# A change to a kernel

A Trainium2 kernel in raw Bass. Each change is traced through the code before it is run; then its result is given, and at the end why.

## The inputs

From the reference program:

~~~python
kernel_name = 'mk_seq_preln_d1_jaxref_r8_7ce3b1'
~~~

The reference program's inputs, by name, type and shape:

~~~text
L0_attn_x: float32 [4, 1024, 128]
L0_attn_Wqkv: float32 [128, 384]
L0_attn_Wout: float32 [128, 128]
L0_ffn_group_centroids: float32 [8, 128]
L0_ffn_expert_centroids: float32 [32, 128]
L0_ffn_bias: float32 [32]
L0_ffn_wg: float32 [32, 128, 256]
L0_ffn_wu: float32 [32, 128, 256]
L0_ffn_wd: float32 [32, 256, 128]
L0_ffn_sg: float32 [128, 256]
L0_ffn_su: float32 [128, 256]
L0_ffn_sd: float32 [256, 128]
~~~

## The kernel

This version passes the check below. Parts that the changes do not touch are left out, as marked.

~~~python
from collections import namedtuple
from contextlib import ExitStack
import concourse.bass as bass
from concourse import mybir
F32 = mybir.dt.float32
F32R = mybir.dt.float32r
BF16 = mybir.dt.bfloat16
U32 = mybir.dt.uint32
ALU = mybir.AluOpType
ACT = mybir.ActivationFunctionType
AX = mybir.AxisListType
P = 128
H, DH, WIN = 16, 8, 64
# ... lines 14 to 21 left out
PW = 2 * P
NX = 4
NU = PW // P * H // 4
NEG = -1e30
NE, NGR, TOPG, TOPK = 32, 8, 4, 4
EPG = NE // NGR
FF = 256
EPS = 1e-5
Tile = namedtuple("Tile", "n half b")
def tile_of(half, b):
    return Tile(2 * half + b, half, b)
def constants(N, T):
    import numpy as np
    cap = max(1, int(N / NE * TOPK * 1.25))
# ... lines 36 to 45 left out
    fields = {
# ... lines 47 to 56 left out
        "pair": ((p[:, None, None] * (N // P) + np.arange(N // P)[None, :, None]) * TOPK + np.arange(TOPK)).reshape(P, -1),
# ... lines 58 to 60 left out
    at, where = 0, {}
# ... lines 62 to 65 left out
def block_kernel(nc, x, w_qkv, w_out, group_c, expert_c, bias, w_g, w_u, w_d, s_g, s_u, s_d, const, out, where, cap):
    BT, T, D = x.shape
    N = BT * T
    NT = N // P
    NP = N // PW
    NSLOT = NE * cap
    ST = cap // P
    ROW = D + 2
    OOB = float(1 << 20)
# ... lines 75 to 81 stand in the diff
    def group_of(n):
        return [g for g, (first, last) in enumerate(GROUPS) if first <= 2 * n < last][0]
    NB = 3
    NZERO = 8
    FILL_ROWS = (0, 52, 103, P)
    NFILL = 4
    assert all(n * ST >= PW * k for k, n in enumerate(FILL_ROWS[:3])) and cap <= 3 * PW
    assert D == P and cap % P == 0 and NT % 2 == 0 and H * DH == D and T % PW == 0 and T // PW == NX
# ... lines 90 to 92 left out
    pairs_d = nc.dram_tensor("pair_results", [N * TOPK, D], F32, kind="Internal").ap()
    q_d = nc.dram_tensor("rotated_queries", [NP, NPART, DH, NS, NG * PW], BF16, kind="Internal").ap()
    k_d = nc.dram_tensor("rotated_keys", [NP, NPART, DH, NS, NG * (WIN + PW)], BF16, kind="Internal").ap()
    slots_v = slots_d.rearrange("(e p j) c -> e p (j c)", p=P, j=ST)
    pairs_v = pairs_d.rearrange("(p t k) d -> t p (k d)", p=P, k=TOPK)
    with ExitStack() as ctx:
# ... lines 99 to 103 left out
        bank = [bank_pairs[i // 2][:, i % 2] for i in range(8)]
        x_all = sb("x_all", [P, NT, D])
        xT_all = sb("xT_all", [P, WIN + N])
        xfT_all = xT_all[:, WIN:WIN + N]
# ... lines 108 to 114 left out
        wqkv = sb("wqkv", [P, 3 * D])
        wp = sb("wp", [P, 2, D])
        wsw = sb("wsw", [P, 2, D])
        wout = sb("wout", [P, D])
# ... lines 119 to 125 left out
        cent = sb("cent", [NGR + NE, D])
        cent_sq = sb("cent_sq", [NGR + NE, D])
# ... lines 128 to 132 left out
        st1 = sb("st1", [P, NT, 6])
        st2 = sb("st2", [P, 2, 6])
        mv1 = sb("mv1", [P, NT, 2])
        mv2 = sb("mv2", [P, 2, 2, 2])
        ve1 = sb("ve1", [P, NT])
        pn = sb("pn", [P, NT])
        off1 = sb("off1", [P, NT])
# ... lines 140 to 143 left out
        xn = sb("xn", [P, 2, D])
# ... lines 145 to 154 left out
        on = sb("on", [P, 2, D])
# ... lines 156 to 177 left out
        sgw = sb("sgw", [P, FF])
        suw = sb("suw", [P, FF])
        sdw = sb("sdw", [P, 2, D])
        wgu = sb("wgu", [P, 2, 2, FF])
        wdn = sb("wdn", [P, 2, 2, D])
        fill = sb("fill", [P, ST, ROW])
        zero = sb("zero", [P, TOPK * D])
        xg = sb("xg", [P, 2, ST, ROW])
        ypair = sb("ypair", [P, 2, ST, 2])
        yidx = sb("yidx", [P, 2, ST], U32)
        with ExitStack() as attention_only:
            qS = sb("qS", [P, NX, NG, PW], BF16, attention_only)
            kS = sb("kS", [P, NX, NG, WIN + PW], BF16, attention_only)
            pt = sb("pt", [P, NU, 512], F32, attention_only)
# ... lines 192 to 195 left out
        sact = sb("sact", [P, 2, 2, 512])
        yout = sb("yout", [P, 2, ST, D])
        rload = sb("rload", [P, NR, TOPK, D])
        results = [rload[:, 2 * c:2 * c + 2] for c in range(NR // 2)]
        names = """const_loaded tab_loaded x_first x_next x_loaded wqkv_loaded attn_w_loaded w_loaded cent_loaded fill_done zero_done
        zeroed cent_sum cent_len cent_unit centT_done centT_evac casts pick_cast fills swapped strip_fill strip_pen key_lead
        st1_done mv1_done ve1_ready n_pow off1_ready xn_ready xnT_done xnT_evac proj_done rope_c rope_s rope_sum split_hi split_rest split_mid split_lo
        qk_written v_done v_evac v_prev vals_zero p1_scores p1_reduced negm mT_done mT_evac
        p2_scores exp_done pv_done pv_evac pvT_done recip onorm oT_done oT_evac wout_done x1_ready ln2 powers_set w_pow off2_ready unit_ready xf_ready xf_copied
        xfT_done xfT_evac router_done sc_ready route gate_exp gate_done sel_ready acc_ready pos_done
        pos_read slots slot_ready sh_gu sh_act sh_mul sh_down sh_added
        xgT_done xgT_hi xgT_lo wgu_hi wgu_lo gu_done h_act h_mul down_done y_evac ypair_ready yidx_ready half_sum comb_step stored""".split()
        S = namedtuple("Semaphores", names)(*[sem(n) for n in names])
# ... lines 209 to 216 left out
        def wait(eng, s, value):
            if not (isinstance(value, int) and value < 1):
                eng.wait_ge(s, value)
        def hold(eng):
            eng.nop(nofuse=True)
        def attention_steps(step):
            for tau in range(-1, NP + 6):
                step(*[tau - k if 0 <= tau - k < NP else None for k in (-1, 0, 2, 3, 4, 5, 6)])
        def lagged_steps(eng, step, count, ahead):
            FIRST = 3
            LAST = FIRST + (count - 1 - FIRST) // 2 * 2
            lags = range(-1 if ahead else 0, 2)
            def straight(n):
                step(*[tile_of((n - k) // 2, (n - k) % 2) if 0 <= n - k < count else None for k in lags])
            for n in range(-1 if ahead else 0, FIRST):
                straight(n)
            with eng.Fori(0, (LAST - FIRST) // 2) as i:
                for c in range(2):
# ... lines 235 to 244 stand in the diff
            sp.dma_start(x_all[:, 0:4, :], x_v[:, 0:4, :]).then_inc(S.x_first, 16)
            sp.dma_start(cst[:, :], const[:, 0:TAB]).then_inc(S.const_loaded, 16)
            sp.dma_start(x_all[:, 4:12, :], x_v[:, 4:12, :]).then_inc(S.x_next, 16)
            sp.dma_start(tabs[:, :, :], const[:, TAB:TAB + 2 * T].rearrange("p (w t) -> p w t", w=2))\
              .then_inc(S.tab_loaded, 16)
            sp.wait_ge(S.wqkv_loaded, 16)
            sp.dma_start(x_all[:, 12:NT, :], x_v[:, 12:NT, :]).then_inc(S.x_loaded, 16)
            def load_wgu(e, c):
# ... lines 253 to 258 left out
            def zero_pairs():
                per = NT // NZERO
                for i in range(NZERO):
                    sp.dma_start(pairs_d.rearrange("(p t k) d -> p t (k d)", p=P, k=TOPK)[:, i * per:(i + 1) * per],
                                 zero[:, :].unsqueeze(1).broadcast_to([P, per, TOPK * D])).then_inc(S.zeroed, 16)
            def fill_slots(part, first, last):
                per = NE // NFILL
                lo, hi = FILL_ROWS[part:part + 2]
                for i in range(first, last):
                    sp.dma_start(slots_v[i * per:(i + 1) * per, lo:hi].rearrange("e p c -> p e c"),
                                 fill[lo:hi, :, :].rearrange("p j c -> p (j c)").unsqueeze(1)
                                 .broadcast_to([hi - lo, per, ST * ROW])).then_inc(filled[part], 16)
            def write_part(m, a):
                for w, (to, (first, step, count), lead) in enumerate(((q_d, Q_SLOTS[a], WIN), (k_d, K_SLOTS[a], 0))):
                    if w and a == 0:
                        sp.wait_ge(S.key_lead, m + 1)
                    rows = to[m, first:first + step * (count - 1) + 1:step].rearrange("n d s (g t) -> (d s g) n t", g=NG)
# ... lines 276 to 280 left out
            for m in range(NP):
# ... lines 282 to 287 left out
                wait(sp, S.p2_scores, NU * (m - NX + 1))
# ... lines 289 to 299 left out
                if m == NX:
                    sp.dma_start(sgw[:, :], s_g).then_inc(S.w_loaded, 16)
                    sp.dma_start(suw[:, :], s_u).then_inc(S.w_loaded, 16)
                    sp.dma_start(sdw[:, :, :], s_d.rearrange("(c p) n -> p c n", c=2)).then_inc(S.w_loaded, 16)
# ... lines 304 to 308 left out
            for b in range(NB):
                sp.wait_ge(dispatched[b], 16 * 2 * TOPK * len(range(b, NP, NB)))
# ... lines 311 to 329 left out
            for b in range(2):
                sp.wait_ge(y_sent[b], 16 * ST * (NE // 2))
# ... lines 332 to 339 left out
            for q in range(NR // 2, NT // 2):
# ... lines 341 to 343 left out
        def _(pool):
# ... lines 345 to 349 left out
            g.memset(fill[:, :, 0:D], 0.0).then_inc(S.fill_done, 1)
            g.memset(fill[:, :, D:D + 1], OOB).then_inc(S.fill_done, 1)
            g.memset(fill[:, :, D + 1:ROW], 0.0).then_inc(S.fill_done, 1)
# ... lines 353 to 370 left out
            def step(n, f, p, s, w, r, z):
                y = z - 1 if z is not None and 0 < z and z - 1 + 4 < NP else None
                def dispatch(m, j, k):
                    g.indirect_dma_start(
                        out=slots_d, out_offset=bass.IndirectOffsetOnAxis(ap=sidx[:, m % NB, j, k:k + 1], axis=0),
                        in_=xfe[:, m % NB, j, k, :], in_offset=None, bounds_check=NSLOT - 1,
                        oob_is_err=False).then_inc(dispatched[m % NB], 16)
                def paced(maxima_done):
                    if p is not None:
                        pool.wait_ge(S.p1_reduced, NU * p + maxima_done)
# ... lines 381 to 428 left out
            attention_steps(step)
            pool.wait_ge(S.zeroed, 16 * NZERO)
            def scatter(e, c, more):
                pool.wait_ge(S.yidx_ready, e + 1)
                for j in range(ST):
                    if j == 3 and more:
                        pool.wait_ge(S.h_mul, 4 * e + 8)
                    pool.wait_ge(S.y_evac, ST * e + (j + 1))
                    hold(pool)
                    g.indirect_dma_start(
                        out=pairs_d, out_offset=bass.IndirectOffsetOnAxis(ap=yidx[:, c, j:j + 1], axis=0),
                        in_=yout[:, c, j, :], in_offset=None, bounds_check=N * TOPK - 1,
# ... lines 441 to 447 left out
        def _(act):
            a = nc.scalar
            act.dma_start(wqkv[:, :], w_qkv).then_inc(S.wqkv_loaded, 16)
            act.dma_start(cent[0:NGR, :], group_c).then_inc(S.cent_loaded, 16)
            act.dma_start(cent[NGR:NGR + NE, :], expert_c).then_inc(S.cent_loaded, 16)
            act.dma_start(wout[:, :], w_out).then_inc(S.attn_w_loaded, 16)
            act.dma_start(bias_b[:, :], bias.rearrange("(o e) -> o e", o=1).broadcast_to([P, NE]))\
               .then_inc(S.attn_w_loaded, 16)
            act.wait_ge(S.cent_loaded, 32)
            a.activation(cent_sq[:, :], cent[:, :], ACT.Square, accum_out=cent_n[:, 0:1]).then_inc(S.cent_sum, 1)
# ... lines 458 to 463 stand in the diff
                        wait(act, S.pv_done, 2 * (s - 1) + (j + 1))
                        for st in range(NS):
                            u = 4 * j + NS * c + st
                            act.wait_ge(S.p2_scores, NU * s + (u + 1))
                            a.activation(pt[:, u], bank[2 + st][:, :], ACT.Exp, scale=QK_SCALE).then_inc(S.exp_done, 1)
                def values_out(m, j):
                    if m is not None:
                        act.wait_ge(S.pv_done, 2 * m + (j + 1))
                        wait(act, S.pvT_done, 2 * m - 1 + j)
                        a.copy(pvT[:, j], bank[6][:, :]).then_inc(S.pv_evac, 1)
# ... lines 474 to 481 left out
                if n is not None:
                    act.wait_ge(S.off1_ready, group_of(n) + 1)
                    wait(act, S.xnT_done, n)
                    for t in (2 * n, 2 * n + 1):
                        a.activation(xn[:, t % 2], x_all[:, t, :], ACT.Identity, bias=off1[:, t:t + 1], scale=pn[:, t:t + 1])\
                         .then_inc(S.xn_ready, 1)
                exponentials(0, 0)
                if r is not None:
                    act.wait_ge(S.off2_ready, r + 1)
                    wait(act, dispatched[r % NB], 16 * 2 * TOPK * (r // NB))
                    for j in range(2):
                        a.activation(xfe[:, r % NB, j, :, 0:D], x_all[:, 2 * r + j:2 * r + j + 1, :].broadcast_to([P, TOPK, D]),
                                     ACT.Identity, bias=off2[:, j:j + 1], scale=pout[:, r % 2, 0, j:j + 1])\
                         .then_inc(S.xf_ready, 1)
                if z is not None:
                    act.wait_ge(S.route, 16 * z + 15)
                    wait(act, S.gate_done, 2 * z)
# ... lines 499 to 504 stand in the diff
                if f is not None:
                    lead = parts[:, f % 2, :, 1, 0:WIN]
                    wait(act, S.qk_written, 16 * 6 * (f - 1))
                    if f % NX:
                        act.wait_ge(S.split_lo, f)
                        a.copy(lead, parts[:, 1 - f % 2, :, 1, PW:]).then_inc(S.key_lead, 1)
                    else:
                        a.copy(lead, field("zero").unsqueeze(2).broadcast_to([P, 3, WIN])).then_inc(S.key_lead, 1)
                    act.wait_ge(S.rope_sum, f + 1)
                    wait(act, S.qk_written, 16 * 6 * (f - 1))
                    a.copy(parts[:, f % 2, 0, :, WIN:], rr[:, :, :]).then_inc(S.split_hi, 1)
                if s is None:
                    middle()
                if r is not None:
                    a.copy(xfe[:, r % NB, :, :, D:D + 1],
                           pair[:, 2 * TOPK * r:2 * TOPK * (r + 1)].rearrange("p (j k o) -> p j k o", j=2, o=1))\
                     .then_inc(S.xf_copied, 1)
                values_out(s, 0)
# ... lines 523 to 528 stand in the diff
                    if p == 0:
                        act.wait_ge(S.vals_zero, 1)
                        act.wait_ge(S.fills, 3)
                    wait(act, S.pv_done, 2 * (p - 1))
                    new = bank[4][:, 0:PW].rearrange("p (j h d) -> p j h d", j=2, h=H)
                    b = p % 2
                    a.copy(vals[:, b, :, 1, :, 0:DH], new).then_inc(S.v_evac, 1)
                    a.copy(vals[WIN:P, b, :, 0, :, 0:DH], new[0:WIN]).then_inc(S.v_evac, 1)
# ... lines 537 to 539 left out
                        a.copy(vals[0:WIN, b, 0, 0, :, 0:DH], vals[WIN:P, 1 - b, 1, 1, :, 0:DH]).then_inc(S.v_prev, 1)
                if s is not None:
                    middle()
                if f == 1:
                    a.copy(pick[:, :, :], field("head_rows").unsqueeze(2).broadcast_to([P, NG, P])).then_inc(S.pick_cast, 1)
                exponentials(1, 1)
                if p is not None:
                    act.wait_ge(S.mT_done, p + 1)
# ... lines 548 to 560 stand in the diff
                        act.wait_ge(S.gu_done, 8 * e.n + (4 * ch + 2 * h + 1))
                        a.activation(hact[:, e.b, h, ch * CH:(ch + 1) * CH], bank[2 + h][:, 0:CH], ACT.Silu)\
                         .then_inc(S.h_act, 1)
                if en is not None:
                    act.wait_ge(wgu_arrived[en.b], 32 * (en.half + 1))
                    wait(act, S.gu_done, 8 * (en.n - 1))
                    a.copy(wgu_parts[:, en.b, 0], wgu[:, en.b]).then_inc(S.wgu_hi, 1)
                if e is not None:
                    wait(act, S.down_done, e.n - 1)
                    silu(0)
                if ed is not None:
                    act.wait_ge(S.down_done, ed.n + 1)
                    wait(act, y_sent[ed.b], 16 * ST * ed.half)
                    act.wait_ge(S.ypair_ready, ed.n + 1)
                    hold(act)
                    for j in range(ST):
                        a.activation(yout[:, ed.b, j], bank[6 + j // 4][:, j % 4 * D:(j % 4 + 1) * D], ACT.Copy,
                                     scale=ypair[:, ed.b, j, 1:2]).then_inc(S.y_evac, 1)
# ... lines 579 to 585 stand in the diff
            act.wait_ge(S.stored, 16 * NT // 2)
        @block.tensor
        def _(pe):
# ... lines 589 to 594 stand in the diff
                    if u == 0:
                        pe.wait_ge(S.casts, 6)
                        pe.wait_ge(S.centT_evac, 1)
                        pe.wait_ge(S.strip_fill, 2)
                        pe.wait_ge(S.strip_pen, 1)
                    if u == NU * p:
                        pe.wait_ge(strips[p % NX], 16 * 2 * NS * (p // NX + 1))
                    wait(pe, S.p1_reduced, u)
                    for st in range(NS):
                        rows = slice(STRIP * st, STRIP * (st + 1))
                        for hb in range(2):
                            mm(bank[st][hb * WIN:(hb + 1) * WIN, :].rearrange("p (c j) -> p c j", c=4),
                               ident_b[rows, rows], maskq_b[rows, :].unsqueeze(1).broadcast_to([STRIP, 4, P]),
                               start=True, stop=False, skip_group_check=True)
                    for i in range(4):
                        for st in range(NS):
                            rows = slice(STRIP * st, STRIP * (st + 1))
                            for hb in range(2):
                                at = j * P + hb * WIN
                                last = mm(bank[st][hb * WIN:(hb + 1) * WIN, i * P:(i + 1) * P],
# ... lines 615 to 619 left out
                def second_scores(j, c):
                    u = NU * s + 4 * j + NS * c
# ... lines 622 to 625 left out
                    if u == NU * s:
                        pe.wait_ge(S.mT_evac, s + 1)
                    wait(pe, S.exp_done, u)
                    for st in range(NS):
                        rows = slice(STRIP * st, STRIP * (st + 1))
                        mm(bank[2 + st][:, :].rearrange("p (c j) -> p c j", c=4), maskq_b[rows, :],
                           eye2_b[rows, :].unsqueeze(1).broadcast_to([STRIP, 4, P]),
                           start=True, stop=False, skip_group_check=True)
                    for i in range(4):
                        for st in range(NS):
                            rows = slice(STRIP * st, STRIP * (st + 1))
                            mm(bank[2 + st][:, i * P:(i + 1) * P], pick[rows, 4 * c + i, :], mT[rows, j * P:(j + 1) * P],
                               start=False, stop=False, skip_group_check=True)
                    for i in range(4):
                        for hb in range(2):
                            for st in range(NS):
                                rows = slice(STRIP * st, STRIP * (st + 1))
                                at = j * P + hb * WIN
                                last = mm(bank[2 + st][:, i * P + hb * WIN:i * P + (hb + 1) * WIN],
# ... lines 645 to 649 left out
                def weighted_values(m, j, c):
                    pe.wait_ge(S.exp_done, NU * m + 4 * j + NS * (c + 1))
                    if c == 0:
                        wait(pe, S.pv_evac, 2 * m + j)
                        wait(pe, S.onorm, m)
                    for i in range(0, 4, 2):
                        for hb in range(2):
                            for ii in (i, i + 1):
                                for st in range(NS):
# ... lines 659 to 661 left out
                                    last = mm(bank[6][32 * (h % 4):32 * (h % 4 + 1), to:to + WIN],
# ... lines 663 to 674 left out
                def projection_swapped():
# ... lines 676 to 678 left out
                    for c in range(2):
                        last = mm(bank[5][:, c * PW:(c + 1) * PW], wsw[:, c], xT_all[:, WIN + f * PW:WIN + (f + 1) * PW],
                                  start=True, stop=True)
                    last.then_inc(S.proj_done, 1)
                def projection():
# ... lines 684 to 688 left out
                    for c in range(2):
                        last = mm(bank[4][:, c * PW:(c + 1) * PW], wp[:, c], xT_all[:, WIN + f * PW:WIN + (f + 1) * PW],
# ... lines 691 to 708 left out
                if w is not None:
                    pe.wait_ge(S.pv_evac, 2 * w + 2)
                    pe.wait_ge(S.mT_evac, min(w + 2, NP))
                    wait(pe, S.x1_ready, w)
# ... lines 713 to 717 left out
                if z is not None:
                    pe.wait_ge(S.sel_ready, z + 1)
                    wait(pe, S.acc_ready, z)
                    pe.wait_ge(S.v_evac, 3 * min(z + 4, NP))
                    both = bank[4][:, 0:2 * NE].rearrange("p (j e) -> p j e", j=2)
                    m = marks[:, z % 2]
                    mm(both, before_b[:, :], m[:, 1:3], start=True, stop=False, skip_group_check=True)
                    mm(both, ones_b[:, :], m[:, 0:1].broadcast_to([P, 2, NE]), start=False, stop=False,
# ... lines 726 to 731 stand in the diff
                    first_scores(0, 1)
                if f is not None and s is not None:
                    projection()
                if s is not None:
                    second_scores(0, 1)
                if w is not None:
                    pe.wait_ge(S.onorm, w + 1)
                    for j in range(2):
# ... lines 740 to 748 left out
                if w is not None:
                    pe.wait_ge(S.oT_evac, w + 1)
                    for j in range(2):
                        last = mm(bank[7][:, PW + j * D:PW + (j + 1) * D], oT[:, j * P:(j + 1) * P], wout[:, :],
                                  start=True, stop=True)
                    last.then_inc(S.wout_done, 1)
                if r is not None:
# ... lines 756 to 760 left out
                    for j in range(2):
                        last = nc.tensor.transpose(bank[5][:, j * P:(j + 1) * P], xfe[:, r % NB, j, 0, 0:D], ident)
# ... lines 763 to 765 left out
                if p is not None:
# ... lines 767 to 771 left out
                    for j in range(2):
                        at = WIN + p * PW + j * P
                        last = mm(bank[4][:, j * D:(j + 1) * D], xT_all[:, at:at + P], wqkv[:, 2 * D:3 * D],
                                  start=True, stop=True)
                    last.then_inc(S.v_done, 1)
                if p is not None:
                    first_scores(1, 1)
                if r is not None:
                    pe.wait_ge(S.xfT_evac, r + 1)
                    for j in range(2):
                        at = PW + j * (NGR + NE)
# ... lines 783 to 788 stand in the diff
                if p is not None:
                    pe.wait_ge(S.negm, 2 * p + 2)
                    if w is not None:
                        pe.wait_ge(S.x1_ready, w + 1)
                    for j in range(2):
                        last = nc.tensor.transpose(bank[7][:, :].bitcast(BF16)[:, j * P:(j + 1) * P],
# ... lines 795 to 827 stand in the diff
                        for w in range(2):
                            wait(pe, (S.h_act, S.h_mul)[w],
                                 4 * e.n + (2 * ch + h - 1) if not isinstance(e.n, int) or e.n else 2 * ch + h - 1)
                            for wp, xp in ((0, 0), (0, 1), (1, 0)):
                                last = mm(bank[2 + 2 * w + h][:, 0:CH],
                                          wgu_parts[:, e.b, wp, w, h * P:(h + 1) * P],
                                          xgT_parts[:, e.b, xp, ch * CH:(ch + 1) * CH],
                                          start=(wp + xp == 0), stop=(wp == 1))
                            last.then_inc(S.gu_done, 1)
                if en is not None:
                    pe.wait_ge(xg_arrived[en.b], 16 * (en.half + 1))
                    wait(pe, S.xgT_lo, 2 * en.n)
                    for j in range(ST):
                        tt = nc.tensor.transpose(bank[j // 4][:, j % 4 * P:(j % 4 + 1) * P], xg[:, en.b, j, 0:D],
                                                 ident[:, :])
                        if j == 3 or j == ST - 1:
# ... lines 844 to 849 left out
                if ed is not None:
                    pe.wait_ge(wdn_arrived[ed.b], 16 * (ed.half + 1))
                    pe.wait_ge(S.h_mul, 4 * ed.n + 4)
                    wait(pe, S.y_evac, ST * ed.n)
                    for j in range(ST):
                        for h in range(2):
                            last = mm(bank[6 + j // 4][:, j % 4 * D:(j % 4 + 1) * D],
                                      hact[:, ed.b, h, j * P:(j + 1) * P], wdn[:, ed.b, h, :],
                                      start=(h == 0), stop=(h == 1))
                    last.then_inc(S.down_done, 1)
                if e is not None:
                    gate_up(1)
# ... lines 862 to 868 stand in the diff
            v.memset(ones_b[:, :], 1.0).then_inc(S.casts, 1)
            dve.wait_ge(S.wqkv_loaded, 16)
            for w in range(2):
                given = wqkv[:, w * D:(w + 1) * D].rearrange("p (g s c i) -> p c i s g", s=NS, c=2, i=HALF)
                into = wsw[:, w].rearrange("p (c i s g) -> p c i s g", c=2, i=HALF, s=NS)
                for c in range(2):
                    v.tensor_copy(into[:, c], given[:, 1 - c]).then_inc(S.swapped, 1)
                v.tensor_copy(wp[:, w].rearrange("p (d s g) -> p d s g", s=NS, g=NG),
                              wqkv[:, w * D:(w + 1) * D].rearrange("p (g s d) -> p d s g", s=NS, d=DH))\
                 .then_inc(S.swapped, 1)
            def statistics(first, last):
                for t in range(first, last):
                    v.bn_stats(st1[:, t], x_all[:, t, :]).then_inc(S.st1_done, 1)
# ... lines 882 to 885 left out
            def variances(group):
                first, last = GROUPS[group]
                dve.wait_ge(S.mv1_done, last)
                v.tensor_scalar(ve1[:, first:last], mv1[:, first:last, 1], EPS, None, ALU.add).then_inc(S.ve1_ready, 1)
            def offsets(group):
                first, last = GROUPS[group]
                dve.wait_ge(S.n_pow, group + 1)
                v.scalar_tensor_tensor(off1[:, first:last], mv1[:, first:last, 0], -1.0, pn[:, first:last], ALU.mult, ALU.mult)\
                 .then_inc(S.off1_ready, 1)
            dve.wait_ge(S.x_first, 16)
            for g in range(2):
                statistics(*GROUPS[g])
# ... lines 898 to 903 stand in the diff
                by_head = lambda bk: bk[:, :].rearrange("p (h d) -> p h d", h=H)
                def maxima(j, c):
                    dve.wait_ge(S.p1_scores, NU * p + 4 * j + NS * (c + 1))
                    v.tensor_reduce(mx[:, j, :, 4 * c:4 * c + 4], bank_pairs[0][:, :, :].rearrange("p s (c j) -> p s c j", c=4),
                                    AX.X, ALU.max).then_inc(S.p1_reduced, NS)
                top = mx[:, :, :, :].rearrange("p j s g -> p (j s) g")
                minus_part = lambda part: mp[:, :, :, part * NG:(part + 1) * NG].rearrange("p j s g -> p (j s) g")
                def minus():
                    dve.wait_ge(S.p1_reduced, NU * (p + 1))
# ... lines 913 to 915 left out
                    v.tensor_scalar(minus_part(0), top, -1.0, None, ALU.mult).then_inc(S.negm, 1)
                    dve.wait_ge(S.negm, 2 * p + 1)
                    v.scalar_tensor_tensor(minus_part(1), top, -1.0, minus_part(0), ALU.mult,
                                           ALU.subtract).then_inc(S.negm, 1)
                def rotate():
# ... lines 921 to 930 left out
                    for q, (t, bk, done) in ((1, (tb, bank[5], S.rope_s)), (0, (ta, bank[4], S.rope_c))):
                        dve.wait_ge(S.proj_done, 2 * f + 2 - q)
                        v.tensor_tensor(t[:, :, :], bk[:, :].rearrange("p (c t) -> p c t", c=2),
                                        tabs[:, q:q + 1, at:at + PW].broadcast_to([P, 2, PW]), ALU.mult).then_inc(done, 1)
# ... lines 935 to 939 left out
                    v.tensor_tensor(rr[:, :, :], ta[:, :, :], tb[:, :, :], ALU.add).then_inc(S.rope_sum, 1)
# ... lines 941 to 950 left out
                def low():
# ... lines 952 to 954 left out
                def normalise():
# ... lines 956 to 960 left out
                    v.tensor_tensor(on[:, :, :].rearrange("p j (h d) -> p j h d", h=H), sums[:, :, :, 0:DH],
                                    rec[:, :, :].unsqueeze(3).broadcast_to([P, 2, H, DH]), ALU.mult).then_inc(S.onorm, 1)
                def add_attention():
                    dve.wait_ge(S.wout_done, w + 1)
                    xs = x_all[:, 2 * w:2 * w + 2, :]
                    v.tensor_tensor(xs, xs, bank[7][:, PW:2 * PW].rearrange("p (j d) -> p j d", j=2), ALU.add)\
                     .then_inc(S.x1_ready, 1)
                def second_stats():
                    dve.wait_ge(S.x1_ready, w + 1)
# ... lines 970 to 976 left out
                def lengths():
# ... lines 978 to 980 left out
                    v.tensor_scalar(pin[:, 0:2], var.unsqueeze(1).broadcast_to([P, 2, 2]), EPS, None, ALU.add).then_inc(S.ln2, 1)
                    v.tensor_scalar(pin[:, 2], var, float(D), 1e-24 * EPS, ALU.mult, ALU.max).then_inc(S.ln2, 1)
                def second_norm():
                    dve.wait_ge(S.w_pow, r + 1)
                    wait(dve, S.xf_ready, 2 * r)
                    v.scalar_tensor_tensor(off2[:, :], mv2[:, r % 2, :, 0], -1.0, pout[:, r % 2, 0], ALU.mult, ALU.mult)\
                     .then_inc(S.off2_ready, 1)
                    v.tensor_tensor(unit[:, :], pout[:, r % 2, 1], pout[:, r % 2, 2], ALU.mult).then_inc(S.unit_ready, 1)
                def scores():
                    dve.wait_ge(S.router_done, r + 1)
                    dve.wait_ge(S.unit_ready, r + 1)
                    v.tensor_tensor(sc[:, :, :], bank[5][:, PW:PW + 2 * (NGR + NE)].rearrange("p (j e) -> p j e", j=2),
                                    unit[:, :].unsqueeze(2).broadcast_to([P, 2, NGR + NE]), ALU.mult)\
# ... lines 994 to 997 left out
                    v.tensor_tensor(es[:, :, :], sc[:, :, NGR:NGR + NE],
                                    bias_b[:, :].unsqueeze(1).broadcast_to([P, 2, NE]), ALU.add).then_inc(S.route, 1)
                def groups():
# ... lines 1001 to 1013 left out
                    v.tensor_reduce(gsel[:, :, :], geq[:, :, :, :], AX.X, ALU.add).then_inc(S.route, 1)
                def masked():
                    dve.wait_ge(S.route, 16 * r + 7)
                    v.tensor_scalar(gpen[:, :, :], gsel[:, :, :], 1e9, -1e9, ALU.mult, ALU.add).then_inc(S.route, 1)
                    v.tensor_tensor(by_group(es2[:, :, :]), by_group(es[:, :, :]),
                                    gsel[:, :, :].unsqueeze(3).broadcast_to([P, 2, NGR, EPG]), ALU.mult)\
                     .then_inc(S.route, 1)
                    dve.wait_ge(S.route, 16 * r + 9)
                    v.tensor_tensor(by_group(es[:, :, :]), by_group(es2[:, :, :]),
                                    gpen[:, :, :].unsqueeze(3).broadcast_to([P, 2, NGR, EPG]), ALU.add)\
# ... lines 1024 to 1036 left out
                def mark():
# ... lines 1038 to 1043 left out
                    with nc.allow_low_precision("marks are 0 or 1"):
                        v.tensor_reduce(marks[:, r % 2, 1:3], oh[:, :, :, :].rearrange("p j k e -> p j e k"), AX.X, ALU.add)\
                         .then_inc(S.sel_ready, 1)
                def totals():
# ... lines 1048 to 1050 left out
                    with nc.allow_low_precision("whole numbers under 256"):
                        v.tensor_reduce(marks[:, 1 - r % 2, 0], marks[:, r % 2].rearrange("p a e -> p e a"), AX.X, ALU.add)\
                         .then_inc(S.acc_ready, 1)
                def places():
# ... lines 1055 to 1059 left out
                    v.scalar_tensor_tensor(place[:, :, :], over[:, :, :], OOB, both, ALU.mult, ALU.add)\
                     .then_inc(S.pos_read, 1)
                def chosen():
                    dve.wait_ge(S.pos_read, z + 1)
                    v.tensor_tensor(ohp[:, :, :, :], oh[:, :, :, :],
                                    place[:, :, :].unsqueeze(2).broadcast_to([P, 2, TOPK, NE]), ALU.mult).then_inc(S.slots, 1)
                    dve.wait_ge(S.slots, 2 * z + 2)
                    wait(dve, dispatched[z % NB], 16 * 2 * TOPK * (z // NB))
                    with nc.allow_low_precision("one whole number and zeros"):
                        v.tensor_reduce(sidx[:, z % NB], ohp[:, :, :, :], AX.X, ALU.add).then_inc(S.slot_ready, 1)
                def gates():
                    dve.wait_ge(S.gate_exp, 2 * z + 2)
                    v.reciprocal(exr[:, :], exs[:, :]).then_inc(S.gate_done, 1)
                    dve.wait_ge(S.gate_done, 2 * z + 1)
                    v.tensor_tensor(xfe[:, z % NB, :, :, D + 1], ex4[:, :, :],
                                    exr[:, :].unsqueeze(2).broadcast_to([P, 2, TOPK]), ALU.mult).then_inc(S.gate_done, 1)
                def at(m, operation, *args):
                    if m is not None:
                        operation(*args)
# ... lines 1079 to 1089 stand in the diff
                at(z, chosen)
                at(w, normalise)
                at(p, maxima, 0, 1)
# ... lines 1093 to 1098 stand in the diff
                at(w, add_attention)
                at(w, second_stats)
                at(p, maxima, 1, 1)
                at(p, minus)
                at(w, lengths)
                at(r, scores)
                at(r, groups)
                if s is not None:
                    at(f, low)
                at(r, masked)
# ... lines 1109 to 1114 stand in the diff
                                 v.tensor_copy(before_b[:, :], field("before")),
                                 v.tensor_copy(maskq_b[:, :], field("maskq")),
                                 v.tensor_copy(eye2_b[:, :], field("eye2")),
                                 v.tensor_copy(marks[:, 0, 0], field("first"))):
                        copy.then_inc(S.casts, 1)
                    dve.wait_ge(S.cent_len, 3)
                    v.tensor_scalar(cent_sq[:, :], cent[:, :], cent_n[:, 2:3], None, ALU.mult).then_inc(S.cent_unit, 1)
                    dve.wait_ge(S.centT_done, 1)
                    v.tensor_copy(centT[:, :], bank[0][:, 0:NGR + NE]).then_inc(S.centT_evac, 1)
# ... lines 1124 to 1145 stand in the diff
                for k in range(2):
                    dve.wait_ge(S.half_sum, q + 1)
                    if k:
                        dve.wait_ge(S.comb_step, CSTEPS * q + 1)
                    v.tensor_tensor(xp, xp, two[:, :, k], ALU.add).then_inc(S.comb_step, 1)
            def expert_step(en, e, ed):
                def times_up(ch):
                    for h in range(2):
# ... lines 1154 to 1156 left out
                        v.tensor_tensor(hs, hs, bank[4 + h][:, 0:CH], ALU.mult).then_inc(S.h_mul, 1)
                if ed is not None:
                    dve.wait_ge(S.ypair_ready, ed.n + 1)
                    wait(dve, y_sent[ed.b], 16 * ST * ed.half)
# ... lines 1161 to 1175 left out
                if en is not None:
                    dve.wait_ge(S.wgu_hi, en.n + 1)
                    v.tensor_tensor(wgu_parts[:, en.b, 1], wgu[:, en.b], wgu_parts[:, en.b, 0].bitcast(F32),
                                    ALU.subtract).then_inc(S.wgu_lo, 1)
                if e is not None:
                    times_up(1)
                if en is not None:
                    wait(dve, S.yidx_ready, en.n - 1)
# ... lines 1184 to 1199 stand in the diff
def kernel(**inputs):
    import numpy as _np
    import concourse.bacc as _bacc
    from concourse import mybir as _mybir
    from concourse.bass_utils import run_bass_kernel_spmd as _run
    nc = _bacc.Bacc("TRN2", target_bir_lowering=False, num_devices=1)
    arrays, args = {}, []
    for name in _INS:
# ... lines 1208 to 1218 left out
~~~

## The check

Each version is built for the chip and then run in the instruction-level simulator with its race detector on. The run must end, and the outputs must be finite and agree with the reference within bounds. A version can fail by a data race, a semaphore race, a deadlock, NaN or inf, wrong values, a read of memory that it has not written, or a refusal by the build. The simulator fills memory that was never written with NaN and refuses most reads of bytes that still belong to an earlier tile.

## Change 1, to the kernel above

~~~diff
--- before.py
+++ after.py
@@ -75,7 +75,9 @@
     QK_SCALE = float(DH) ** -0.5
     CH = cap // 2
     TAB = where["cos"][0]
-    SHARED_EARLY = 2
+    NM = N // 512
+    DRAIN = 4
+    EARLY = 6
     NR = 16
     CSTEPS = 2
     GROUPS = ((0, 2), (2, 4), (4, 12), (12, 20), (20, 28), (28, 32))
@@ -235,10 +237,6 @@
                     step(*[tile_of(i + (FIRST + c - k) // 2, (FIRST + c - k) % 2) for k in lags])
             for n in range(LAST, count + 1):
                 straight(n)
-        def shared_steps(step, start, end):
-            for m in range(start, end + 1):
-                step(tile_of(m // 2, m % 2) if m < end else None,
-                     tile_of((m - 1) // 2, (m - 1) % 2) if m > start else None)
         block = ctx.enter_context(nc.Block())
         @block.sync
         def _(sp):
@@ -458,6 +456,11 @@
             act.wait_ge(S.const_loaded, 16)
             a.copy(vals[:, :, :, :, :, :].rearrange("p x j b h c -> p (x j b h c)"),
                    field("zero").broadcast_to([P, 2 * 2 * 2 * H * 32])).then_inc(S.vals_zero, 1)
+            def shared_silu(m):
+                for h in range(2):
+                    act.wait_ge(S.sh_gu, 4 * m + (2 * h + 1))
+                    wait(act, S.sh_down, m - 1)
+                    a.activation(sact[:, m % 2, h], bank[h][:, :], ACT.Silu).then_inc(S.sh_act, 1)
             def step(n, f, p, s, w, r, z):
                 def exponentials(j, c):
                     if s is not None:
@@ -499,6 +502,10 @@
                     for j in range(2):
                         a.activation(ex4[:, j], ed4[:, j], ACT.Exp, accum_out=exs[:, j:j + 1]).then_inc(S.gate_exp, 1)
                 exponentials(0, 1)
+                if w == NP - 1:
+                    shared_silu(0)
+                if r == NP - 1:
+                    shared_silu(2)
                 if w is not None:
                     act.wait_ge(S.oT_done, w + 1)
                     a.copy(oT[:, :], bank[7][:, 0:PW]).then_inc(S.oT_evac, 1)
@@ -523,6 +530,10 @@
                 if r is not None:
                     act.wait_ge(S.xfT_done, r + 1)
                     a.copy(xfT_all[:, r * PW:(r + 1) * PW], bank[5][:, 0:PW]).then_inc(S.xfT_evac, 1)
+                if w == NP - 1:
+                    shared_silu(1)
+                if r == NP - 1:
+                    shared_silu(3)
                 exponentials(1, 0)
                 if p is not None:
                     act.wait_ge(S.v_done, p + 1)
@@ -548,13 +559,8 @@
                     wait(act, S.p2_scores, NU * p)
                     a.copy(mT[:, :], bank[7][:, :].bitcast(BF16)[:, 0:PW]).then_inc(S.mT_evac, 1)
             attention_steps(step)
-            def shared_step(m, _):
-                if m is not None:
-                    for h in range(2):
-                        act.wait_ge(S.sh_gu, 4 * m.n + (2 * h + 1))
-                        wait(act, S.sh_down, m.n - 1)
-                        a.activation(sact[:, m.b, h], bank[h][:, :], ACT.Silu).then_inc(S.sh_act, 1)
-            shared_steps(shared_step, 0, SHARED_EARLY)
+            for m in range(DRAIN, NM):
+                shared_silu(m)
             def expert_step(en, e, ed):
                 def silu(ch):
                     for h in range(2):
@@ -579,7 +585,6 @@
                 if e is not None:
                     silu(1)
             lagged_steps(act, expert_step, NE, True)
-            shared_steps(shared_step, SHARED_EARLY, N // 512)
             with act.Fori(0, NT // 2) as i:
                 act.wait_ge(S.comb_step, CSTEPS * (i + 1))
                 act.dma_start(out_v[:, bass.ds(2 * i, 2), :], x_all[:, bass.ds(2 * i, 2), :]).then_inc(S.stored, 16)
@@ -589,6 +594,31 @@
             mm = nc.tensor.matmul
             pe.wait_ge(S.const_loaded, 16)
             pe.wait_ge(S.wqkv_loaded, 16)
+            def shared_gate_up(m):
+                if m == 0:
+                    pe.wait_ge(S.w_loaded, 16 * 3)
+                    pe.wait_ge(S.p1_reduced, NU * NP)
+                    pe.wait_ge(S.exp_done, NU * NP)
+                pe.wait_ge(S.xfT_evac, 2 * m + 2)
+                for h in range(2):
+                    cols = slice(h * P, (h + 1) * P)
+                    wait(pe, S.sh_act, 2 * m + (h - 1) if m else 0)
+                    mm(bank[h][:, :], sgw[:, cols], xfT_all[:, m * 512:(m + 1) * 512], start=True, stop=True).then_inc(S.sh_gu, 1)
+                    wait(pe, S.sh_mul, 2 * m + (h - 1) if m else 0)
+                    mm(bank[2 + h][:, :], suw[:, cols], xfT_all[:, m * 512:(m + 1) * 512], start=True, stop=True)\
+                      .then_inc(S.sh_gu, 1)
+            def shared_down(m):
+                pe.wait_ge(S.sh_mul, 2 * m + 2)
+                if m == 0:
+                    pe.wait_ge(S.onorm, NP)
+                if m == 1:
+                    pe.wait_ge(S.x1_ready, NP)
+                wait(pe, S.sh_added, m - 1)
+                for j in range(4):
+                    for h in range(2):
+                        last = mm(bank[6 + m % 2][:, j * D:(j + 1) * D], sact[:, m % 2, h, j * P:(j + 1) * P], sdw[:, h, :],
+                                  start=(h == 0), stop=(h == 1))
+                last.then_inc(S.sh_down, 1)
             def step(n, f, p, s, w, r, z):
                 def first_scores(j, c):
                     u = NU * p + 4 * j + NS * c
@@ -726,6 +756,11 @@
                        skip_group_check=True)
                     mm(both[:, 1], ones_b[:, :], m[:, 1], start=False, stop=True, skip_group_check=True)\
                       .then_inc(S.pos_done, 1)
+                if w == NP - 1:
+                    shared_gate_up(0)
+                if r == NP - 1:
+                    shared_gate_up(2)
+                    shared_down(1)
                 if f is not None and s is not None:
                     projection_swapped()
                 if p is not None:
@@ -783,6 +818,12 @@
                         last = mm(bank[5][:, at:at + NGR + NE], xfT_all[:, r * PW + j * P:r * PW + (j + 1) * P],
                                   centT[:, :], start=True, stop=True)
                     last.then_inc(S.router_done, 1)
+                if w == NP - 1:
+                    shared_gate_up(1)
+                    shared_down(0)
+                if r == NP - 1:
+                    shared_gate_up(3)
+                    shared_down(2)
                 if s is not None:
                     second_scores(1, 1)
                     weighted_values(s, 1, 0)
@@ -795,33 +836,15 @@
                                                    mp[:, j].rearrange("p s c -> p (s c)"), ident_b[:, :])
                     last.then_inc(S.mT_done, 1)
             attention_steps(step)
-            pe.wait_ge(S.w_loaded, 16 * 3)
-            pe.wait_ge(S.p1_reduced, NU * NP)
-            pe.wait_ge(S.exp_done, NU * NP)
+            for m in range(DRAIN, EARLY):
+                shared_gate_up(m)
+                shared_down(m - 1)
+            shared_down(EARLY - 1)
+            pe.wait_ge(S.sh_act, 2 * EARLY)
+            pe.wait_ge(S.sh_mul, 2 * EARLY)
+            pe.wait_ge(S.sh_added, EARLY)
             pe.wait_ge(S.pos_read, NP)
             pe.wait_ge(S.sc_ready, NP)
-            pe.wait_ge(S.pv_evac, 2 * NP)
-            pe.wait_ge(S.x1_ready, NP)
-            def shared_step(m, md):
-                if m is not None:
-                    for h in range(2):
-                        cols = slice(h * P, (h + 1) * P)
-                        wait(pe, S.sh_act, 2 * m.n + (h - 1) if not isinstance(m.n, int) or m.n else 0)
-                        mm(bank[h][:, :], sgw[:, cols], xfT_all[:, bass.ts(m.n, 512)], start=True, stop=True)\
-                          .then_inc(S.sh_gu, 1)
-                        wait(pe, S.sh_mul, 2 * m.n + (h - 1) if not isinstance(m.n, int) or m.n else 0)
-                        mm(bank[2 + h][:, :], suw[:, cols], xfT_all[:, bass.ts(m.n, 512)], start=True, stop=True)\
-                          .then_inc(S.sh_gu, 1)
-                if md is not None:
-                    pe.wait_ge(S.sh_mul, 2 * md.n + 2)
-                    wait(pe, S.sh_added, md.n - 1)
-                    for j in range(4):
-                        for h in range(2):
-                            last = mm(bank[4 + md.b][:, j * D:(j + 1) * D], sact[:, md.b, h, j * P:(j + 1) * P],
-                                      sdw[:, h, :], start=(h == 0), stop=(h == 1))
-                    last.then_inc(S.sh_down, 1)
-            shared_steps(shared_step, 0, SHARED_EARLY)
-            pe.wait_ge(S.sh_added, SHARED_EARLY)
             def expert_step(en, e, ed):
                 def gate_up(ch):
                     for h in range(2):
@@ -862,7 +885,12 @@
             lagged_steps(pe, expert_step, NE, True)
             pe.wait_ge(S.h_act, 4 * NE)
             pe.wait_ge(S.h_mul, 4 * NE)
-            shared_steps(shared_step, SHARED_EARLY, N // 512)
+            pe.wait_ge(S.y_evac, ST * NE)
+            for m in range(EARLY, NM):
+                shared_gate_up(m)
+                if m > EARLY:
+                    shared_down(m - 1)
+            shared_down(NM - 1)
         @block.vector
         def _(dve):
             v = nc.vector
@@ -898,6 +926,16 @@
                 variances(g)
             for g in range(2):
                 offsets(g)
+            def shared_product(m):
+                for h in range(2):
+                    dve.wait_ge(S.sh_act, 2 * m + (h + 1))
+                    dve.wait_ge(S.sh_gu, 4 * m + (2 * h + 2))
+                    v.tensor_tensor(sact[:, m % 2, h], sact[:, m % 2, h], bank[2 + h][:, :], ALU.mult).then_inc(S.sh_mul, 1)
+            def shared_add(m):
+                dve.wait_ge(S.sh_down, m + 1)
+                xs = x_all[:, 4 * m:4 * m + 4, :]
+                v.tensor_tensor(xs, xs, bank[6 + m % 2][:, :].rearrange("p (t d) -> p t d", d=D), ALU.add)\
+                 .then_inc(S.sh_added, 1)
             def step(n, f, p, s, w, r, z):
                 row = lambda t: x_all[:, t, :]
                 by_group = lambda ap: ap.rearrange("p j (g e) -> p j g e", g=NGR)
@@ -1079,11 +1117,11 @@
                 if s is None:
                     at(f, rotate)
                     at(f, rest)
+                    at(f, low)
                     if f is not None:
                         offsets(f + 2)
                     if f == 2:
                         offsets(5)
-                    at(f, low)
                 at(p, maxima, 0, 0)
                 at(r, second_norm)
                 at(z, places)
@@ -1093,6 +1131,11 @@
                 if s is not None:
                     at(f, rotate)
                 at(z, gates)
+                if w == NP - 1:
+                    shared_product(0)
+                if r == NP - 1:
+                    shared_product(2)
+                    shared_add(1)
                 at(p, maxima, 1, 0)
                 if s is not None:
                     at(f, rest)
@@ -1109,6 +1152,12 @@
                 at(r, experts)
                 at(r, mark)
                 at(r, totals)
+                if w == NP - 1:
+                    shared_product(1)
+                    shared_add(0)
+                if r == NP - 1:
+                    shared_product(3)
+                    shared_add(2)
                 if f == 0:
                     dve.wait_ge(S.const_loaded, 16)
                     for copy in (v.tensor_copy(ident_b[:, :], ident),
@@ -1124,22 +1173,15 @@
                     dve.wait_ge(S.strip_fill, 2)
                     v.tensor_copy(kS[:, 0, :, 0:WIN], field("pen").unsqueeze(2).broadcast_to([P, NG, WIN])).then_inc(S.strip_pen, 1)
             attention_steps(step)
-            def shared_step(m, md):
-                if m is not None:
-                    for h in range(2):
-                        dve.wait_ge(S.sh_act, 2 * m.n + (h + 1))
-                        dve.wait_ge(S.sh_gu, 4 * m.n + (2 * h + 2))
-                        v.tensor_tensor(sact[:, m.b, h], sact[:, m.b, h], bank[2 + h][:, :], ALU.mult)\
-                         .then_inc(S.sh_mul, 1)
-                if md is not None:
-                    dve.wait_ge(S.sh_down, md.n + 1)
-                    xs = x_all[:, bass.ds(4 * md.n, 4), :]
-                    v.tensor_tensor(xs, xs, bank[4 + md.b][:, :].rearrange("p (t d) -> p t d", d=D), ALU.add)\
-                     .then_inc(S.sh_added, 1)
-            shared_steps(shared_step, 0, SHARED_EARLY)
+            for m in range(DRAIN, EARLY):
+                shared_product(m)
+                shared_add(m - 1)
+            shared_add(EARLY - 1)
             def combine(q):
                 c = q % (NR // 2)
                 dve.wait_ge(r_arrived[c], 16 * (q // (NR // 2) + 1))
+                if q == 0:
+                    dve.wait_ge(S.sh_added, NM)
                 two = results[c]
                 v.tensor_tensor(two[:, :, 0:2], two[:, :, 0:2], two[:, :, 2:TOPK], ALU.add).then_inc(S.half_sum, 1)
                 xp = x_all[:, 2 * q:2 * q + 2, :]
@@ -1184,16 +1226,12 @@
                     wait(dve, S.y_evac, ST * (en.n - 1))
                     v.tensor_copy(ypair[:, en.b], xg[:, en.b, :, D:ROW]).then_inc(S.ypair_ready, 1)
             lagged_steps(dve, expert_step, NE, True)
-            def shared_and_combine(m, md):
-                shared_step(m, md)
-                if md is not None and md.n > SHARED_EARLY and md.n < N // 512 - 1:
-                    q = 2 * (md.n - SHARED_EARLY - 1)
-                    dve.wait_ge(S.sh_added, md.n)
-                    combine(q)
-                    combine(q + 1)
-            shared_steps(shared_and_combine, SHARED_EARLY, N // 512)
-            dve.wait_ge(S.sh_added, N // 512)
-            for q in range(2 * (N // 512 - SHARED_EARLY - 2), NT // 2):
+            for m in range(EARLY, NM):
+                shared_product(m)
+                if m > EARLY:
+                    shared_add(m - 1)
+            shared_add(NM - 1)
+            for q in range(NT // 2):
                 combine(q)
 _INS = ["L0_attn_x", "L0_attn_Wqkv", "L0_attn_Wout", "L0_ffn_group_centroids", "L0_ffn_expert_centroids",
         "L0_ffn_bias", "L0_ffn_wg", "L0_ffn_wu", "L0_ffn_wd", "L0_ffn_sg", "L0_ffn_su", "L0_ffn_sd"]
~~~

### Trace

1. The diff, hunk by hunk.
 - Constants: `SHARED_EARLY` goes; `NM = N // 512`, `DRAIN = 4` and `EARLY = 6` come in.
 - `shared_steps` is removed.
 - ACT: `shared_silu(m)` (banks 0 and 1, `sact`, `sh_gu`, `sh_down`, `sh_act`) is defined. It is called for m = 0..3 inside the attention steps and as `for m in range(DRAIN, NM)` after them. The call after the expert loop is removed.
 - PE: `shared_gate_up(m)` (banks 0-3) and `shared_down(m)` (bank 6 or 7, formerly 4 or 5) are defined. They are called inside the steps, then for 4..5, then for 6..7 after the experts. Waits on `pv_evac` and `x1_ready` are moved or dropped.
 - DVE: `shared_product` and `shared_add` are placed likewise. `low` moves ahead of `offsets`. All `combine` calls move to the end, with a `sh_added` wait.

2. Sizes. `cap` is a multiple of 128 and at most 768, and `52 * ST >= 256` gives ST >= 5. With cap = int(N/32*4*1.25), cap = 640 gives N = 4096; no N that is a multiple of 256 gives 768. So NT = 32 (the last entry of `GROUPS` agrees), NP = 16, NM = 8, ST = 5. The shared blocks are m = 0..7.

3. Which steps carry the new calls? With lags -1, 0, 2, 3, 4, 5, 6, `w == 15` is tau = 19, where r = 14, z = 13 and f, p, s are None. `r == 15` is tau = 20, with z = 14 and w None. The two conditions never hold in one step.

4. Does `low` before `offsets(f + 2)` block? `low` depends on ACT's split at step f, and ACT at that step first needs `off1_ready >= group_of(f + 1) + 1`. For f = 0, n = 1 holds tiles 2 and 3, group 1, so it needs 2, given by the two `offsets(g)` before the steps. For f = 1, n = 2 is group 2, needing 3, given by `offsets(2)` at f = 0. For f = 2, n = 3 is still group 2. No cycle here.

5. Banks at tau = 19. `shared_gate_up(0)` writes banks 0-3. `p1_reduced >= NU * NP` covers the maxima reading banks 0 and 1; `exp_done >= NU * NP` covers the exponentials reading 2 and 3. `xfT_evac >= 2` covers columns 0..511. For m = 0 the conditional gives 0, so there is no wait, and each of the four banks is written once. For m = 1 the waits are sh_act 1 and 2, and sh_mul 1 and 2, which release each bank in turn.

6. Is bank 6 or 7 still in use when `shared_down` writes it? `shared_down(0)` waits `onorm >= 16`, the last normalisation. `shared_down(1)`, on bank 7, waits `x1_ready >= 16`, the last `add_attention`, which reads `bank[7][:, PW:2 * PW]`. For m = 2 to 5, `sh_added >= m - 1` releases the same-parity bank. The transposes on lines 713-717 are left out, but `normalise` is their visible consumer.

7. `sact` is allocated after `attention_only`, so it may lie over `qS`, `kS` and `pt`. ACT's first write to it waits `sh_gu >= 1`. That matmul follows the last scores and weighted values on PE, and the Trainium skill's tensor-engine page says matmuls start and complete in program order. ACT has also seen `pv_done >= 32` in `values_out(15, 1)`. The overlay is safe.

8. `shared_add(m)` writes tiles 4m..4m+3 of `x_all`. ACT read those for `xfe` before `xfT_evac >= 2m + 2`, which gate-up waited for. The chain through `sh_gu`, `sh_mul` and `sh_down` carries that order to DVE.

9. Progress at tau = 19. PE's gate_up(0) needs only earlier steps' results. ACT's silu(0) waits sh_gu 1 and 3. DVE's product(0) follows. PE meanwhile passes `onorm`, which `normalise` gives ahead of product(0). Then gate_up(1), silu(1) (sh_gu 5 and 7), product(1), down(0) and add(0) finish. At tau = 20, gate_up(2) waits sh_act 3 and 4; down(1) needs sh_mul 4; silu(2) needs sh_down 1; silu(3) needs sh_down 2; down(2) needs sh_added 1. All are supplied.

10. After the steps, PE runs `for m in range(DRAIN, EARLY)`: gate_up(4), down(3), gate_up(5), down(4), then down(5). That brings `sh_gu` to 4 * 6 = 24. DVE runs products 4 and 5 and adds 3, 4 and 5, reaching sh_added 6. PE's waits for `2 * EARLY` = 12 and `EARLY` = 6 are met.

11. Does ACT stop at the same block? Its loop is `for m in range(DRAIN, NM): shared_silu(m)`, so m = 4, 5, 6, 7, all before `lagged_steps(act, expert_step, NE, True)`. At m = 6, h = 0 it executes `act.wait_ge(S.sh_gu, 4 * m + (2 * h + 1))`, which is `sh_gu >= 25`. With `sh_gu` at 24, ACT stops there.

12. Who gives increment 25? Only `shared_gate_up(6)`, in PE's `for m in range(EARLY, NM)`, after `lagged_steps(pe, ...)` and after `pe.wait_ge(S.h_act, 4 * NE)`, that is 128. `h_act` is incremented only in ACT's `expert_step`, behind the blocked wait. PE's expert loop itself stalls sooner: gate-up waits on `h_act` to reuse its banks, and `ed` waits on `h_mul`, whose product follows ACT's Silu. So PE needs ACT's experts and ACT needs PE's gate-up for block 6: a closed cycle. ACT's queue is FIFO per the skill's PSUM page, so the later experts cannot pass the wait.

13. Could another engine break it? Pool, SP and DVE never increment `sh_gu` in the printed code. DVE's split of 4..5 before and 6..7 after matches PE, so only ACT's order is out of step.

14. The remaining part, `combine`, waits `sh_added >= NM` and comes after the cycle. The drain-phase accesses were found ordered in steps 5 to 8, so no race is expected to show earlier. The forecast is a deadlock on every schedule: ACT holds at `sh_gu >= 25` while PE holds in the expert loop for `h_act`.

Verdict before the run: it deadlocks (chance of passing: 2 in 100).

### Result

The version deadlocked.

~~~text
DeadlockException: Deadlock detected!
simulate(): machine quiescent with 7 timeline(s) still parked — deadlock:
  Core 0: ACT waits for PE, PE waits for ACT.
  The program has branches, so an instruction said to be still to come may never run.
  Core 0: ACT is stuck at I-2378 (EventSemaphore, just before kernel.py:463): sh_gu (Sem181) is 24 and must be >= 25. PE I-8204 (Matmult, kernel.py:606) would add 1, but comes 262 instructions after I-7827, where PE is stuck; 7 more instructions would add to it.
  Core 0: PE is stuck at I-7827 (EventSemaphore, just before kernel.py:855): wgu_hi (Sem189) is 0 and must be >= 1. ACT I-2390 (TensorCopy, kernel.py:573) would add 1, but comes 8 instructions after I-2378, where ACT is stuck; 5 more instructions would add to it.
  Core 0: PL is stuck at I-10657 (FusedRegOps, just before kernel.py:436): yidx_ready (Sem197) is 0 and must be >= 1. DVE I-10281 (TensorCopy, kernel.py:1203) would add 1, but comes 17 instructions after I-10254, where DVE is stuck; 5 more instructions would add to it.
  Core 0: DVE is stuck at I-10254 (TensorTensor, kernel.py:1220): wgu_hi (Sem189) is 0 and must be >= 1. ACT I-2390 (TensorCopy, kernel.py:573) would add 1, but comes 8 instructions after I-2378, where ACT is stuck; 5 more instructions would add to it.
  Core 0: SP is stuck at I-350 (DMACopy, kernel.py:256): ypair_ready (Sem196) is 0 and must be >= 1. DVE I-10255 (TensorCopy, kernel.py:1227) would add 1, but comes 1 instruction after I-10254, where DVE is stuck; 5 more instructions would add to it.
~~~

## Trying a fix

Step 11 found this fault and step 12 closed its cycle. The message matches: ACT stands at `sh_gu` 24, needing 25, in block 6's Silu, while PE stands at `wgu_hi` 0 in its expert loop. The repair must divide ACT's blocks at `EARLY`, as PE and DVE do.

~~~diff
--- before.py
+++ after.py
@@ -560,5 +560,5 @@
                     a.copy(mT[:, :], bank[7][:, :].bitcast(BF16)[:, 0:PW]).then_inc(S.mT_evac, 1)
             attention_steps(step)
-            for m in range(DRAIN, NM):
+            for m in range(DRAIN, EARLY):
                 shared_silu(m)
             def expert_step(en, e, ed):
@@ -586,4 +586,6 @@
                     silu(1)
             lagged_steps(act, expert_step, NE, True)
+            for m in range(EARLY, NM):
+                shared_silu(m)
             with act.Fori(0, NT // 2) as i:
                 act.wait_ge(S.comb_step, CSTEPS * (i + 1))
~~~

ACT now needs only `sh_gu` 23 before the experts, which PE supplies, and starts block 6 after its last expert Silu. There PE's waits on `h_act`, `h_mul` and `y_evac` free banks 0-3, 6 and 7, and `sh_down` 5 and 6 free `sact`. Blocks 0 to 5 already ran without a reported race. The main risk is the untested tail: all of `combine` now runs last, against left-out SP reloads of `rload`. Chance of passing: 90 in 100.

The patched version passed the check.

The run confirms that ACT's blocks, divided at `EARLY`, end the cycle, and that the tail, `combine` included, finishes in the simulator; the patched version was not run on a chip. The patch cures the fault: it drops no wait and gives up no part of the change, since PE and DVE already keep blocks 6 and 7 until after the experts. The two edits were tested together, not singly. The forecast's claim that PE's waits on `h_act`, `h_mul` and `y_evac` free banks 0-3, 6 and 7 rests, for banks 0 and 1, on left-out lines: in the expert loop those banks hold the transposes of `xg`, and their evacuation is not printed.

## Why change 1 failed

The rule comes from the code: ACT and PE each execute their own stream in order, so ACT must not wait for a shared block ahead of its expert loop when PE issues that block only after its own expert loop, which needs ACT's expert work. Before the change, one constant, `SHARED_EARLY`, split the blocks on ACT, PE and DVE alike.

A chip would hang too (not run): the code holds a closed cycle of waits, and the Trainium skill's hang page names an unsatisfiable set of semaphore waits as a cause.

The trace in hindsight. The forecast before the first run was right, and steps 11 and 12 decided it.

Step 12 is false in "gate-up waits on `h_act` to reuse its banks" as PE's first stall, and step 14 in "PE holds in the expert loop for `h_act`": the message has PE at `wgu_hi`. For expert 0 the first positive `h_act` wait is 1, at ch = 1, h = 0, so it is not PE's first stop. PE's `wgu_hi` wait is on left-out lines, though ACT's `.then_inc(S.wgu_hi, 1)` is printed. The cycle stands.

The patched version's pass bears out, for the simulator, the findings of steps 4 to 8 on the reordering, the banks and the overlay.

To carry over. When a producer's and a consumer's loop over the same blocks is split around another loop, compare the split point on every engine, and compare the consumer's last awaited count with the increments the producer has issued by then.
